# A change to a kernel

A Trainium2 kernel in raw Bass. Each change is traced through the code before it is run; then its result is given, and at the end why.

## The inputs

The reference program's inputs, by name, type and shape:

~~~text
x: float32 [64, 128, 384]
adj: float32 [64, 128, 128]
L0_gnn_W_left: float32 [2, 384, 384]
L0_gnn_W_right: float32 [2, 384, 384]
L0_gnn_W_lin: float32 [2, 384, 384]
L0_gnn_b_lin: float32 [2, 384]
L0_gnn_ln_a: float32 [2, 384]
L0_gnn_ln_b: float32 [2, 384]
L1_gnn_Wq: float32 [384, 384]
L1_gnn_Wk: float32 [384, 384]
L1_gnn_Wv: float32 [384, 384]
L1_gnn_bv: float32 [384]
L1_gnn_Wo: float32 [384, 384]
L1_gnn_bo: float32 [384]
~~~

## The kernel

This version passes the check below. Parts that the changes do not touch are left out, as marked.

~~~python
from contextlib import ExitStack
import concourse.bass as bass
from concourse import mybir
from concourse.alu_op_type import AluOpType as ALU
ACT = mybir.ActivationFunctionType
F32 = mybir.dt.float32
F16 = mybir.dt.float16
AX = mybir.AxisListType.X
P = 128
BU = 2
COLS = BU * P
HEADS = 12
GROUPS = 4
# ... lines 14 to 19 left out
class Unit:
    def __init__(self, n, half, parity):
        self.n, self.half, self.parity = n, half, parity
    @property
    def first(self):
        return isinstance(self.n, int) and self.n == 0
def even(k):
# ... lines 27 to 50 stand in the diff
    HC = H // P
    D = H // HEADS
    UNITS = N // BU
    LOOPS = (UNITS - 2) // 2
    assert UNITS == 2 * LOOPS + 2 and HC * GROUPS == HEADS and D * GROUPS == P
# ... lines 56 to 60 left out
    out_u = out.rearrange("(u b) s h -> u s b h", b=BU)
    with ExitStack() as ctx:
        def sb(name, shape, dt=F32):
            return ctx.enter_context(nc.sbuf_tensor(name, shape, dt))
        def sem(name):
            return ctx.enter_context(nc.semaphore(name))
# ... lines 67 to 85 left out
        lin = sb("lin", [P, BU, H + 1])
# ... lines 87 to 103 left out
        x1 = sb("x1", [P, BU, H])
# ... lines 105 to 110 left out
        probs = sb("probs", [P, BU, HEADS, P])
# ... lines 112 to 118 left out
        prob_scale = sb("prob_scale", [P, BU, HEADS])
# ... lines 120 to 127 left out
        result = sb("result", [P, BU, H])
        x_loaded = [sem(f"x_loaded{p}") for p in range(2)]
        adj_loaded = [sem(f"adj_loaded{p}") for p in range(2)]
        weight_loaded = [sem(f"weight_loaded{k}") for k in range(3)]
        rows_loaded = sem("rows_loaded")
        weight_hi_ready = sem("weight_hi_ready")
        weight_ready = sem("weight_ready")
# ... lines 135 to 149 stand in the diff
        att_ready = Steps(sem("att_ready"), ["layer0", "layer1"])
        var_ready = Steps(sem("var_ready"), ["layer0", "layer1", "x1"])
        root_ready = Steps(sem("root_ready"), ["layer0", "layer1", "x1"])
        coef_ready = Steps(sem("coef_ready"), ["layer0", "layer1", "x1"])
        hT_ready = Steps(sem("hT_ready"), ["hi", "lo"])
        affine_step = Steps(sem("affine_step"), ["scaled", "shifted"])
# ... lines 156 to 165 stand in the diff
        residual_ready = Steps(sem("residual_ready"), ["residual"])
# ... lines 167 to 173 stand in the diff
        result_ready = Steps(sem("result_ready"), ["result"])
        result_stored = sem("result_stored")
        l1_own = Steps(sem("l1_own"), ["nonzero0", "live0", "nonzero1", "live1", "inverse0", "inverse1",
                                       "stats2", "moments2"])
        def loads(unit):
            return 16 * unit.half + 16
        def bank0(use, a=0, b=512):
            return psum[:, l0.bank(use), a:b]
        def bank1(use, a=0, b=512):
            return psum[:, l1.bank(use), a:b]
        block = ctx.enter_context(nc.Block())
        @block.sync
        def _(sp):
            def load_x(p, n):
# ... lines 188 to 201 stand in the diff
                if w >= 3:
                    sp.wait_ge(weight_ready, w - 2)
                sp.dma_start(stage[:, w % 3, :], weights[:, w]).then_inc(weight_loaded[w % 3], 16)
                if w == 1:
                    sp.dma_start(row[:, :, :], rows.partition_broadcast(P)).then_inc(rows_loaded, 16)
                    sp.dma_start(ln_col[:, :, :], cols).then_inc(rows_loaded, 16)
# ... lines 208 to 220 stand in the diff
            def bank_free(banks, unit, use):
# ... lines 222 to 231 stand in the diff
                    for n, (lh, rh) in enumerate(((0, 0), (0, 1), (1, 0))):
                        last = pe.matmul(o, lhs(lh, t), rhs(rh, t), start=(t == 0 and n == 0),
                                         stop=(t == terms - 1 and n == 2))
# ... lines 235 to 237 left out
            def transpose_rows(banks, unit, uses, source, extra=None):
                for k, use in enumerate(uses):
# ... lines 240 to 247 left out
                    last.then_inc(banks.filled.sem, 1)
            def l0_xT(u):
                pe.wait_ge(x_loaded[u.parity], loads(u))
                pe.wait_ge(adj_loaded[u.parity], loads(u))
                transpose_rows(l0, u, ("xT0", "xT1"), x_nat[:, u.parity], adj_nat[:, u.parity])
            def l0_m(u, l, c):
                if c == 0 and l == 0:
                    pe.wait_ge(l0.act_took.sem, l0.act_took.at(u, "xT1"))
                    pe.wait_ge(l0.dve_took.sem, l0.dve_took.at(u, "xT1"))
# ... lines 257 to 265 left out
            def l0_lin(u, l, b):
                use = f"lin{l}_{b}"
                bank_free(l0, u, use)
                split_product(bank0(use, 0, H), lambda h, t: hT_half[h][:, t, b * P:(b + 1) * P],
                              lambda h, t: w_half[h][:, LIN[l], t, :], HC).then_inc(l0.filled.sem, 1)
            def l0_u(u, l):
                use = f"u{l}"
                pe.wait_ge(l0.act_took.sem, l0.act_took.at(u, f"m{l}_2"))
                pe.wait_ge(l0.dve_took.sem, l0.dve_took.at(u, f"m{l}_2"))
# ... lines 275 to 281 left out
                last.then_inc(l0.filled.sem, 1)
            def l0_ctx(u, l):
                pe.wait_ge(att_ready.sem, att_ready.at(u, f"layer{l}"))
                pe.wait_ge(l0.dve_took.sem, l0.dve_took.at(u, f"lin{l}_1"))
                for b in range(BU):
                    use = f"ctx{l}_{b}"
                    bank_free(l0, u, use)
# ... lines 289 to 295 stand in the diff
                pe.wait_ge(x1_ready.sem, x1_ready.at(u, "x1"))
                transpose_rows(l1, u, ("xT0", "xT1"), x1)
            def l1_qk(u, c):
                if c == 0:
                    pe.wait_ge(l1.act_took.sem, l1.act_took.at(u, "xT1"))
                    pe.wait_ge(l1.dve_took.sem, l1.dve_took.at(u, "xT1"))
# ... lines 302 to 307 left out
                last.then_inc(l1.filled.sem, 1)
            def l1_s(u, b):
                if b == 0:
                    pe.wait_ge(l1.act_took.sem, l1.act_took.at(u, "qk2"))
                    pe.wait_ge(l1.dve_took.sem, l1.dve_took.at(u, "qk2"))
                for g0 in (0, 2):
                    for g in (g0, g0 + 1):
                        bank_free(l1, u, f"s{b}_{g}")
                    for c in range(HC):
                        for n, (lh, rh) in enumerate(((0, 0), (0, 1), (1, 0))):
                            for g in (g0, g0 + 1):
# ... lines 319 to 324 left out
                                if c == HC - 1 and n == 2:
                                    mm.then_inc(l1.filled.sem, 1)
            def l1_v(u, b):
                use = f"v{b}"
                bank_free(l1, u, use)
# ... lines 330 to 336 stand in the diff
                    for k in range(4):
                        last = pe.transpose(bank1(use, k * P, (k + 1) * P), probs[:, b, 4 * c + k, :], ident[:, :])
                    last.then_inc(l1.filled.sem, 1)
            def l1_oT(u, b):
                use = f"oT{b}"
                pe.wait_ge(l1.act_took.sem, l1.act_took.at(u, f"pT{b}_{HC - 1}"))
                if b == 0:
                    pe.wait_ge(l1.dve_took.sem, l1.dve_took.at(u, "v1"))
# ... lines 345 to 351 left out
                last.then_inc(l1.filled.sem, 1)
            def l1_y(u, b):
                use = f"y{b}"
                pe.wait_ge(l1.act_took.sem, l1.act_took.at(u, f"oT{b}"))
                pe.wait_ge(l1.dve_took.sem, l1.dve_took.at(u, f"oT{b}"))
# ... lines 357 to 392 stand in the diff
            for l in range(2):
                pe.wait_ge(weight_ready, LIN[l])
                for c in range(HC):
                    l0_m(a, l, c)
                pe.wait_ge(weight_ready, LIN[l] + 1)
                l0_lin(a, l, 0)
                l0_u(a, l)
                l0_lin(a, l, 1)
# ... lines 401 to 411 stand in the diff
                l1_qk(b, c)
            l1_s(b, 0)
# ... lines 414 to 425 stand in the diff
                return t[:, 2 * k:2 * k + n, :].rearrange("p c n -> p (c n)")
            def weight_high(w):
# ... lines 428 to 430 left out
            def l0_xT(u):
                act.wait_ge(l0.filled.sem, l0.filled.at(u, "xT0"))
                act.activation(flat(hT_hi, 0, 2), bank0("xT0"), ACT.Copy).then_inc(l0.act_took.sem, 1)
                act.wait_ge(l0.filled.sem, l0.filled.at(u, "xT1"))
                act.activation(flat(hT_hi, 1, 1), bank0("xT1", 0, COLS), ACT.Copy)
                act.activation(adjT[:, :, :].rearrange("p b n -> p (b n)"), bank0("xT1", COLS), ACT.Copy)\
                   .then_inc(l0.act_took.sem, 1)
            def l0_m(u, l, c):
                act.wait_ge(l0.filled.sem, l0.filled.at(u, f"m{l}_{c}"))
                act.activation(m_hi[:, c].rearrange("p s n -> p (s n)"), bank0(f"m{l}_{c}"), ACT.Copy)\
                   .then_inc(l0.act_took.sem, 1)
            def l0_exp(u, l):
                act.wait_ge(scores_ready.sem, scores_ready.at(u, f"layer{l}"))
                act.activation(expT[:, :, :], scoreT[:, :, :], ACT.Exp, scale=1.0 / (W_SCALE * TEMPER))\
                   .then_inc(exp_ready.sem, 1)
            def l0_norm(u, l):
                act.wait_ge(coef_ready.sem, coef_ready.at(u, f"layer{l}"))
# ... lines 448 to 454 stand in the diff
                    for c in range(2 * k, min(2 * k + 2, HC)):
                        last = act.activation(h_T[:, c, :], bank0(use, c % 2 * COLS, (c % 2 + 1) * COLS), ACT.Relu,
                                              bias=ln_col[:, 1, c:c + 1], scale=ln_col[:, 0, c:c + 1])
                    last.then_inc(l0.act_took.sem, 1)
            def l0_x1(u):
                act.wait_ge(coef_ready.sem, coef_ready.at(u, "x1"))
                for b in range(BU):
                    last = act.activation(x1[:, b, :], y[:, b, :], ACT.Identity,
                                          bias=ln_shift[:, b:b + 1], scale=ln_scale[:, b:b + 1])
                last.then_inc(x1_ready.sem, 1)
            def l1_xT(u):
                for k, use in enumerate(("xT0", "xT1")):
                    n = 2 - k
                    act.wait_ge(l1.filled.sem, l1.filled.at(u, use))
                    act.activation(flat(xT_hi, k, n), bank1(use, 0, n * COLS), ACT.Copy).then_inc(l1.act_took.sem, 1)
            def l1_qk(u, c):
                act.wait_ge(l1.filled.sem, l1.filled.at(u, f"qk{c}"))
                act.activation(qk_hi[:, c].rearrange("p s n -> p (s n)"), bank1(f"qk{c}"), ACT.Copy)\
                   .then_inc(l1.act_took.sem, 1)
# ... lines 474 to 483 stand in the diff
                    act.wait_ge(l1.filled.sem, l1.filled.at(u, f"pT{b}_{c}"))
                    act.activation(probsT[:, b, 4 * c:4 * c + 4, :].rearrange("p k n -> p (k n)"),
                                   bank1(f"pT{b}_{c}"), ACT.Copy).then_inc(l1.act_took.sem, 1)
            def l1_oT(u, b):
                act.wait_ge(l1.filled.sem, l1.filled.at(u, f"oT{b}"))
                act.activation(oT_hi[:, b].rearrange("p c n -> p (c n)"), bank1(f"oT{b}", 0, H), ACT.Copy)\
                   .then_inc(l1.act_took.sem, 1)
            def l1_result(u):
                act.wait_ge(coef2_ready.sem, coef2_ready.at(u, "y2"))
                if not u.first:
                    act.wait_ge(result_stored, 16 * u.n)
                for b in range(BU):
# ... lines 496 to 528 stand in the diff
            a = even(0)
            l0_xT(a)
            for c in range(HC):
                l0_m(a, 0, c)
            for w in range(3, 6):
                weight_high(w)
            l0_exp(a, 0)
            l0_norm(a, 0)
            l0_hT(a)
            for c in range(HC):
                l0_m(a, 1, c)
# ... lines 540 to 563 stand in the diff
                return t[:, 2 * k:2 * k + n, :].rearrange("p c n -> p (c n)")
            def weight_low(w):
                dve.wait_ge(weight_hi_ready, w + 1)
                dve.scalar_tensor_tensor(out=w_lo[:, w].rearrange("p c n -> p (c n)"), in0=stage[:, w % 3, :],
                                         scalar=W_SCALE, in1=w_hi[:, w].rearrange("p c n -> p (c n)"),
                                         op0=ALU.mult, op1=ALU.subtract).then_inc(weight_ready, 1)
            def low_half(banks, unit, use, lo, hi, n):
                dve.wait_ge(banks.act_took.sem, banks.act_took.at(unit, use))
                dve.tensor_tensor(lo, psum[:, banks.bank(use), 0:n], hi, ALU.subtract)\
                   .then_inc(banks.dve_took.sem, 1)
            def l0_xT(u):
                for k, use in enumerate(("xT0", "xT1")):
                    low_half(l0, u, use, flat(hT_lo, k, 2 - k), flat(hT_hi, k, 2 - k), (2 - k) * COLS)
            def l0_m(u, l, c):
                low_half(l0, u, f"m{l}_{c}", m_lo[:, c].rearrange("p s n -> p (s n)"),
                         m_hi[:, c].rearrange("p s n -> p (s n)"), 2 * COLS)
            def l0_lin(u, l, b):
                dve.wait_ge(l0.filled.sem, l0.filled.at(u, f"lin{l}_{b}"))
                dve.tensor_tensor(lin[:, b, 0:H], bank0(f"lin{l}_{b}", 0, H), row[:, B_LIN[l], :], ALU.add)\
                   .then_inc(l0.dve_took.sem, 1)
            def l0_scores(u, l):
# ... lines 585 to 593 left out
            def l0_att(u, l):
                dve.wait_ge(exp_ready.sem, exp_ready.at(u, f"layer{l}"))
                dve.tensor_tensor(attT[:, :, :], expT[:, :, :], adjT[:, :, :], ALU.mult).then_inc(att_ready.sem, 1)
            def l0_stats(u, l):
# ... lines 598 to 611 left out
            def l0_coef(u, l):
# ... lines 613 to 621 left out
            def l0_hT(u):
                dve.wait_ge(l0.act_took.sem, l0.act_took.at(u, "hT1"))
                dve.tensor_copy(hT_hi[:, :, :], h_T[:, :, :]).then_inc(hT_ready.sem, 1)
                dve.wait_ge(hT_ready.sem, hT_ready.at(u, "hi"))
                dve.tensor_tensor(hT_lo[:, :, :], h_T[:, :, :], hT_hi[:, :, :], ALU.subtract)\
                   .then_inc(hT_ready.sem, 1)
            def l0_y(u):
# ... lines 629 to 639 left out
            def l0_y_coef(u):
                dve.wait_ge(root_ready.sem, root_ready.at(u, "x1"))
                dve.tensor_copy(ln_scale[:, :], root[:, :])
                dve.scalar_tensor_tensor(out=ln_shift[:, :], in0=moments[:, :, 0], scalar=-1.0, in1=root[:, :],
                                         op0=ALU.mult, op1=ALU.mult).then_inc(coef_ready.sem, 1)
# ... lines 645 to 647 left out
            def l1_qk(u, c):
                low_half(l1, u, f"qk{c}", qk_lo[:, c].rearrange("p s n -> p (s n)"),
                         qk_hi[:, c].rearrange("p s n -> p (s n)"), 2 * COLS)
            def l1_scores(u, b):
                if b == 0:
                    dve.wait_ge(adj_loaded[u.parity], loads(u))
                bias = adj_nat[:, u.parity, b, :].unsqueeze(1).to_broadcast([P, HC, P])
                for g in range(GROUPS):
                    use = f"s{b}_{g}"
                    dve.wait_ge(l1.filled.sem, l1.filled.at(u, use))
                    dve.scalar_tensor_tensor(out=probs[:, b, g * HC:(g + 1) * HC, :],
# ... lines 659 to 664 stand in the diff
                dve.tensor_reduce(minimum[:, b, :], probs[:, b, :, :], AX, ALU.min)\
                   .then_inc(extrema_ready.sem, 1)
                dve.wait_ge(extrema_ready.sem, extrema_ready.at(u, f"graph{b}"))
# ... lines 668 to 673 left out
            def l1_prob_scale(u, b):
                dve.wait_ge(probs_ready.sem, probs_ready.at(u, f"graph{b}"))
                dve.reciprocal(inverse_sum[:, b, :], prob_sum[:, b, :]).then_inc(l1_own.sem, 1)
                dve.wait_ge(l1_own.sem, l1_own.at(u, f"inverse{b}"))
                dve.scalar_tensor_tensor(out=prob_scale[:, b, :], in0=live[:, b, :], scalar=1.0 / W_SCALE,
                                         in1=inverse_sum[:, b, :], op0=ALU.mult, op1=ALU.mult)\
                   .then_inc(prob_scale_ready.sem, 1)
            def l1_v(u, b):
                dve.wait_ge(l1.filled.sem, l1.filled.at(u, f"v{b}"))
                dve.tensor_tensor(v[:, b, :], bank1(f"v{b}", 0, H), row[:, BV, :], ALU.add)\
                   .then_inc(l1.dve_took.sem, 1)
            def l1_oT(u, b):
                low_half(l1, u, f"oT{b}", oT_lo[:, b].rearrange("p c n -> p (c n)"),
                         oT_hi[:, b].rearrange("p c n -> p (c n)"), H)
            def l1_y(u, b):
                if b == 0:
                    dve.wait_ge(residual_ready.sem, residual_ready.at(u, "residual"))
                dve.wait_ge(l1.filled.sem, l1.filled.at(u, f"y{b}"))
                dve.scalar_tensor_tensor(out=y2[:, b, :], in0=bank1(f"y{b}", 0, H), scalar=1.0 / W_SCALE,
                                         in1=residual[:, b, :], op0=ALU.mult, op1=ALU.add)\
                   .then_inc(l1.dve_took.sem, 1)
            def l1_stats(u):
                dve.wait_ge(l1.dve_took.sem, l1.dve_took.at(u, "y1"))
# ... lines 697 to 702 left out
                   .then_inc(var2_ready.sem, 1)
            def l1_coef(u):
# ... lines 705 to 751 stand in the diff
            dve.wait_ge(rows_loaded, 32)
            for r in (*B_LIN, BV):
                last = dve.tensor_scalar(row[:, r, :], row[:, r, :], W_SCALE, None, ALU.mult)
# ... lines 755 to 757 left out
            l0_xT(a)
            for c in range(HC):
                l0_m(a, 0, c)
            for w in range(3, 6):
# ... lines 762 to 767 stand in the diff
                        weight_low(w)
                l0_lin(a, l, 0)
                l0_scores(a, l)
# ... lines 771 to 786 stand in the diff
            for g in range(BU):
                l1_scores(b, g)
                l1_extrema(b, g)
            l1_v(b, 0)
# ... lines 791 to 802 stand in the diff
                pool.wait_ge(l0.act_took.sem, l0.act_took.at(u, "xT1"))
                pool.tensor_tensor(side_mask[:, :, 0, :], adjT[:, :, :],
                                   tri_left[:, :].unsqueeze(1).to_broadcast([P, BU, P]), ALU.mult)
                pool.tensor_tensor(side_mask[:, :, 1, :], adj_nat[:, u.parity, :, :],
                                   tri_right[:, :].unsqueeze(1).to_broadcast([P, BU, P]), ALU.mult)\
                    .then_inc(masks_ready.sem, 1)
            def l0_root(u, l):
                pool.wait_ge(var_ready.sem, var_ready.at(u, f"layer{l}"))
# ... lines 811 to 817 stand in the diff
                pool.wait_ge(affine_step.sem, affine_step.at(u, "scaled"))
                pool.tensor_tensor(shifted[:, :, :], scaled[:, :, :],
                                   row[:, LN_B1:LN_B1 + 1, :].to_broadcast([P, BU, H]), ALU.add)\
                    .then_inc(affine_step.sem, 1)
            def l0_y_root(u):
                pool.wait_ge(var_ready.sem, var_ready.at(u, "x1"))
                pool.tensor_tensor(root[:, :], spread[:, :], minus_half_power[:, :], ALU.pow)\
                    .then_inc(root_ready.sem, 1)
            def l1_residual(u):
                pool.wait_ge(x1_ready.sem, x1_ready.at(u, "x1"))
                if not u.first:
                    pool.wait_ge(l1.dve_took.sem, l1.dve_took.at(u, "y1", back=1))
                pool.tensor_tensor(residual[:, :, :], x1[:, :, :],
                                   row[:, BO:BO + 1, :].to_broadcast([P, BU, H]), ALU.add)\
                    .then_inc(residual_ready.sem, 1)
            def l1_scale_probs(u, b):
# ... lines 834 to 854 stand in the diff
            pool.memset(half_power[:, :], 0.5)
            pool.memset(minus_half_power[:, :], -0.5).then_inc(const_set, 1)
# ... lines 857 to 864 left out
            a = even(0)
            pool.wait_ge(rows_ready, 1)
            pool.wait_ge(adj_loaded[a.parity], loads(a))
# ... lines 868 to 883 stand in the diff
    import numpy as np
    import concourse.bacc as bacc
# ... lines 886 to 888 left out
    H = x.shape[-1]
    HC = H // 128
# ... lines 891 to 906 left out
~~~

## The check

Each version is built for the chip and then run in the instruction-level simulator with its race detector on. The run must end, and the outputs must be finite and agree with the reference within bounds. A version can fail by a data race, a semaphore race, a deadlock, NaN or inf, wrong values, a read of memory that it has not written, or a refusal by the build. The simulator fills memory that was never written with NaN and refuses most reads of bytes that still belong to an earlier tile. The race detector takes semaphore waits and drains, with what follows from them, as order. Queue order serves between TensorE's matmuls and transposes, except in the row-tile case below; on another engine it does not order a compute instruction's write after an earlier compute instruction's read, whatever the distance. It also counts as data races, when nothing orders them, two engines on one PSUM bank and 32-partition quadrant, reads included; two matmuls from different row tiles of one tiling mode into one bank and quadrant; and two Pool instructions in which different Q7 cores both read or both write the same 16 partitions, the cores being counted from each operand's start partition. A wait on an engine's compute instruction covers its earlier compute instructions. Most reads of SBUF or PSUM bytes last written under another tensor's name are refused, padding included.

## Change 1, to the kernel above

~~~diff
--- before.py
+++ after.py
@@ -27,24 +27,27 @@
     return Unit(2 * k, k, 0)
 def odd(k):
     return Unit(2 * k + 1, k, 1)
+def following(unit):
+    return even(unit.half + 1) if unit.parity else odd(unit.half)
 class Steps:
     def __init__(self, sem, names):
         self.sem, self.names = sem, names
     def at(self, unit, name, back=0):
         return (unit.n - back) * len(self.names) + self.names.index(name) + 1
 class Banks:
-    def __init__(self, first, uses, by_act, by_dve, filled, act_took, dve_took):
-        self.first, self.uses = first, uses
+    def __init__(self, uses, by_act, by_dve, filled, act_took, dve_took):
+        self.banks, uses = uses, list(uses)
+        self.uses = uses
         self.filled = Steps(filled, uses)
         self.act_took = Steps(act_took, [u for u in uses if by_act(u)])
         self.dve_took = Steps(dve_took, [u for u in uses if by_dve(u)])
+        self.readers = [self.act_took, self.dve_took]
     def bank(self, use):
-        return self.first + self.uses.index(use) % 4
+        return self.banks[use]
     def before(self, use):
-        k = self.uses.index(use)
-        if k >= 4:
-            return self.uses[k - 4], 0
-        return [other for j, other in enumerate(self.uses) if j % 4 == k][-1], 1
+        same = [other for other in self.uses if self.banks[other] == self.banks[use]]
+        k = same.index(use)
+        return same[k - 1], int(k == 0)
 def graph_net_kernel(nc, x, adj, weights, rows, cols, out):
     N, S, H = x.shape
     assert S == P and H % P == 0
@@ -135,15 +138,16 @@
         const_set = sem("const_set")
         consts_ready = sem("consts_ready")
         rows_ready = sem("rows_ready")
+        layer_banks = (("m{}_0", 0), ("m{}_1", 1), ("m{}_2", 2), ("lin{}_0", 3), ("u{}", 0), ("lin{}_1", 1),
+                       ("ctx{}_0", 2), ("ctx{}_1", 3))
         l0 = Banks(
-            0,
-            ["xT0", "xT1"]
-            + [s for l in range(2) for s in (
-                [f"m{l}_0", f"m{l}_1", f"m{l}_2", f"lin{l}_0", f"u{l}", f"lin{l}_1", f"ctx{l}_0", f"ctx{l}_1"]
-                + (["hT0", "hT1"] if l == 0 else []))],
-            lambda u: u[0] in "xmhc",
+            {"xT0": 0, "xT1": 1, **{use.format(0): bank for use, bank in layer_banks},
+             "hT0": 0, "hT1": 1, **{use.format(1): bank for use, bank in layer_banks}},
+            lambda u: u[0] in "xmh",
             lambda u: u[0] in "xmluc",
             sem("l0_filled"), sem("l0_act_took"), sem("l0_dve_took"))
+        normed = Steps(sem("normed"), ["ctx0_0", "ctx0_1", "ctx1_0", "ctx1_1"])
+        l0.readers.append(normed)
         masks_ready = Steps(sem("masks_ready"), ["masks"])
         scores_ready = Steps(sem("scores_ready"), ["layer0", "layer1"])
         exp_ready = Steps(sem("exp_ready"), ["layer0", "layer1"])
@@ -156,10 +160,10 @@
         x1_ready = Steps(sem("x1_ready"), ["x1"])
         l0_own = Steps(sem("l0_own"), [f"{s}{l}" for l in range(2) for s in ("stats", "spread", "scale")]
                        + ["y", "ystats", "ymoments"])
+        l1_uses = ["xT0", "xT1", "qk0", "qk1", "qk2"] + [f"s{b}_{g}" for b in range(BU) for g in range(GROUPS)] \
+            + ["v0", "v1"] + [f"pT{b}_{c}" for b in range(BU) for c in range(HC)] + ["oT0", "oT1", "y0", "y1"]
         l1 = Banks(
-            4,
-            ["xT0", "xT1", "qk0", "qk1", "qk2"] + [f"s{b}_{g}" for b in range(BU) for g in range(GROUPS)]
-            + ["v0", "v1"] + [f"pT{b}_{c}" for b in range(BU) for c in range(HC)] + ["oT0", "oT1", "y0", "y1"],
+            {use: 4 + k % 4 for k, use in enumerate(l1_uses)},
             lambda u: u[0] in "xqpo",
             lambda u: u[0] in "xqsvoy",
             sem("l1_filled"), sem("l1_act_took"), sem("l1_dve_took"))
@@ -167,7 +171,7 @@
         extrema_ready = Steps(sem("extrema_ready"), ["graph0", "graph1"])
         probs_ready = Steps(sem("probs_ready"), ["graph0", "graph1"])
         prob_scale_ready = Steps(sem("prob_scale_ready"), ["graph0", "graph1"])
-        probs_scaled = Steps(sem("probs_scaled"), ["graph0", "graph1"])
+        probs_scaled = [Steps(sem(f"probs_scaled{b}"), [f"graph{b}"]) for b in range(BU)]
         var2_ready = Steps(sem("var2_ready"), ["y2"])
         root2_ready = Steps(sem("root2_ready"), ["y2"])
         coef2_ready = Steps(sem("coef2_ready"), ["y2"])
@@ -188,14 +192,16 @@
                 sp.dma_start(x_nat[:, p, :, :], x_u[n]).then_inc(x_loaded[p], 16)
             def load_adj(p, n):
                 sp.dma_start(adj_nat[:, p, :, :], adj_u[n]).then_inc(adj_loaded[p], 16)
-            def phase(a, b, load):
-                if load:
-                    sp.wait_ge(coef_ready.sem, coef_ready.at(b, "x1"))
-                    load_x(1 - a.parity, a.n + 1)
-                    sp.wait_ge(l1.dve_took.sem, l1.dve_took.at(b, "s1_3"))
-                    load_adj(1 - a.parity, a.n + 1)
-                sp.wait_ge(result_ready.sem, result_ready.at(b, "result"))
-                sp.dma_start(out_u[b.n], result[:, :, :]).then_inc(result_stored, 16)
+            def store(c):
+                sp.wait_ge(result_ready.sem, result_ready.at(c, "result"))
+                sp.dma_start(out_u[c.n], result[:, :, :]).then_inc(result_stored, 16)
+            def phase(a, b, c):
+                sp.wait_ge(coef_ready.sem, coef_ready.at(b, "x1"))
+                load_x(1 - a.parity, a.n + 1)
+                if c is not None:
+                    store(c)
+                sp.wait_ge(l1.dve_took.sem, l1.dve_took.at(b, "s1_3"))
+                load_adj(1 - a.parity, a.n + 1)
             load_x(0, 0)
             load_adj(0, 0)
             for w in range(MATS):
@@ -208,13 +214,13 @@
                 if w == 2:
                     load_x(1, 1)
                     load_adj(1, 1)
-            phase(odd(0), even(0), True)
+            phase(odd(0), even(0), None)
             with sp.Fori(0, LOOPS - 1) as i:
-                phase(even(i + 1), odd(i), True)
-                phase(odd(i + 1), even(i + 1), True)
-            phase(even(LOOPS), odd(LOOPS - 1), True)
-            phase(odd(LOOPS), even(LOOPS), False)
-            phase(None, odd(LOOPS), False)
+                phase(even(i + 1), odd(i), even(i))
+                phase(odd(i + 1), even(i + 1), odd(i))
+            phase(even(LOOPS), odd(LOOPS - 1), even(LOOPS - 1))
+            for c in (odd(LOOPS - 1), even(LOOPS), odd(LOOPS)):
+                store(c)
             sp.wait_ge(result_stored, 16 * UNITS)
         @block.tensor
         def _(pe):
@@ -222,10 +228,9 @@
                 old, back = banks.before(use)
                 if back and unit.first:
                     return
-                if old in banks.act_took.names:
-                    pe.wait_ge(banks.act_took.sem, banks.act_took.at(unit, old, back))
-                if old in banks.dve_took.names:
-                    pe.wait_ge(banks.dve_took.sem, banks.dve_took.at(unit, old, back))
+                for took in banks.readers:
+                    if old in took.names:
+                        pe.wait_ge(took.sem, took.at(unit, old, back))
             def split_product(o, lhs, rhs, terms):
                 last = None
                 for t in range(terms):
@@ -289,7 +294,7 @@
                     pe.matmul(bank0(use, 0, H + 1), attT[:, b, :], lin[:, b, :], start=True,
                               stop=True).then_inc(l0.filled.sem, 1)
             def l0_hT(u):
-                pe.wait_ge(l0.act_took.sem, l0.act_took.at(u, "ctx0_1"))
+                pe.wait_ge(normed.sem, normed.at(u, "ctx0_1"))
                 pe.wait_ge(l0.dve_took.sem, l0.dve_took.at(u, "ctx0_1"))
                 transpose_rows(l0, u, ("hT0", "hT1"), z)
             def l1_xT(u):
@@ -330,7 +335,7 @@
                 split_product(bank1(use, 0, H), lambda h, t: xT_half[h][:, t, b * P:(b + 1) * P],
                               lambda h, t: w_half[h][:, WV, t, :], HC).then_inc(l1.filled.sem, 1)
             def l1_pT(u, b):
-                pe.wait_ge(probs_scaled.sem, probs_scaled.at(u, f"graph{b}"))
+                pe.wait_ge(probs_scaled[b].sem, probs_scaled[b].at(u, f"graph{b}"))
                 for c in range(HC):
                     use = f"pT{b}_{c}"
                     bank_free(l1, u, use)
@@ -357,36 +362,49 @@
                 bank_free(l1, u, use)
                 split_product(bank1(use, 0, H), lambda h, t: oT_half[h][:, b, t, :],
                               lambda h, t: w_half[h][:, WO, t, :], HC).then_inc(l1.filled.sem, 1)
-            def phase(a, b):
-                l0_xT(a)
+            def phase(a, b, c, more=True):
                 l0_m(a, 0, 0)
+                if c is not None:
+                    l1_pT(c, 0)
                 l0_m(a, 0, 1)
+                if c is not None:
+                    l1_pT(c, 1)
+                l0_m(a, 0, 2)
+                if c is not None:
+                    l1_oT(c, 0)
+                    l1_oT(c, 1)
+                l0_lin(a, 0, 0)
+                if c is not None:
+                    l1_y(c, 0)
+                    l1_y(c, 1)
                 l1_xT(b)
-                l0_m(a, 0, 2)
+                l0_u(a, 0)
                 l1_qk(b, 0)
-                l0_lin(a, 0, 0)
-                l1_qk(b, 1)
-                l0_u(a, 0)
-                l1_qk(b, 2)
                 l0_lin(a, 0, 1)
                 l0_ctx(a, 0)
+                l1_qk(b, 1)
+                l1_qk(b, 2)
+                l0_hT(a)
                 l1_s(b, 0)
+                l0_m(a, 1, 0)
                 l1_s(b, 1)
-                l0_hT(a)
+                l0_m(a, 1, 1)
+                l0_m(a, 1, 2)
                 l1_v(b, 0)
-                l1_v(b, 1)
-                for c in range(HC):
-                    l0_m(a, 1, c)
                 l0_lin(a, 1, 0)
                 l0_u(a, 1)
                 l0_lin(a, 1, 1)
-                l1_pT(b, 0)
+                l1_v(b, 1)
                 l0_ctx(a, 1)
-                l1_pT(b, 1)
-                l1_oT(b, 0)
-                l1_oT(b, 1)
-                l1_y(b, 0)
-                l1_y(b, 1)
+                if more:
+                    l0_xT(following(a))
+            def l1_end(c):
+                l1_pT(c, 0)
+                l1_pT(c, 1)
+                l1_oT(c, 0)
+                l1_oT(c, 1)
+                l1_y(c, 0)
+                l1_y(c, 1)
             pe.wait_ge(consts_ready, 1)
             a = even(0)
             l0_xT(a)
@@ -401,11 +419,15 @@
                 l0_ctx(a, l)
                 if l == 0:
                     l0_hT(a)
+            l0_xT(odd(0))
             pe.wait_ge(weight_ready, MATS)
-            phase(odd(0), even(0))
-            with pe.Fori(0, LOOPS) as i:
-                phase(even(i + 1), odd(i))
-                phase(odd(i + 1), even(i + 1))
+            phase(odd(0), even(0), None)
+            with pe.Fori(0, LOOPS - 1) as i:
+                phase(even(i + 1), odd(i), even(i))
+                phase(odd(i + 1), even(i + 1), odd(i))
+            phase(even(LOOPS), odd(LOOPS - 1), even(LOOPS - 1))
+            phase(odd(LOOPS), even(LOOPS), odd(LOOPS - 1), more=False)
+            l1_end(even(LOOPS))
             b = odd(LOOPS)
             l1_xT(b)
             for c in range(HC):
@@ -414,12 +436,7 @@
             l1_s(b, 1)
             l1_v(b, 0)
             l1_v(b, 1)
-            l1_pT(b, 0)
-            l1_pT(b, 1)
-            l1_oT(b, 0)
-            l1_oT(b, 1)
-            l1_y(b, 0)
-            l1_y(b, 1)
+            l1_end(b)
         @block.scalar
         def _(act):
             def flat(t, k, n):
@@ -448,7 +465,7 @@
                 for b in range(BU):
                     act.activation(z[:, b, :], bank0(f"ctx{l}_{b}", 0, H), ACT.Identity,
                                    bias=ln_shift[:, b:b + 1], scale=ln_scale[:, b:b + 1])\
-                       .then_inc(l0.act_took.sem, 1)
+                       .then_inc(normed.sem, 1)
             def l0_hT(u):
                 for k, use in enumerate(("hT0", "hT1")):
                     act.wait_ge(l0.filled.sem, l0.filled.at(u, use))
@@ -474,10 +491,10 @@
             def l1_exp(u, b, part):
                 if part == 0:
                     act.wait_ge(extrema_ready.sem, extrema_ready.at(u, f"graph{b}"))
-                for k in range(6 * part, 6 * part + 6):
+                for k in range(3 * part, 3 * part + 3):
                     last = act.activation(probs[:, b, k, :], probs[:, b, k, :], ACT.Exp,
                                           bias=minus_max[:, b, k:k + 1], accum_out=prob_sum[:, b, k:k + 1])
-                if part == 1:
+                if part == 3:
                     last.then_inc(probs_ready.sem, 1)
             def l1_pT(u, b):
                 for c in range(HC):
@@ -496,33 +513,48 @@
                     last = act.activation(result[:, b, :], y2[:, b, :], ACT.Identity,
                                           bias=ln_shift2[:, b:b + 1], scale=root2[:, b:b + 1])
                 last.then_inc(result_ready.sem, 1)
-            def phase(a, b):
-                l0_xT(a)
+            def phase(a, b, c, more=True):
                 l0_m(a, 0, 0)
+                l0_norm(b, 1)
+                if c is not None:
+                    l1_pT(c, 0)
                 l0_m(a, 0, 1)
+                if c is not None:
+                    l1_pT(c, 1)
+                l0_m(a, 0, 2)
+                if c is not None:
+                    l1_oT(c, 0)
+                    l1_oT(c, 1)
+                l0_x1(b)
                 l1_xT(b)
-                l0_m(a, 0, 2)
+                l0_exp(a, 0)
                 l1_qk(b, 0)
+                if c is not None:
+                    l1_result(c)
                 l1_qk(b, 1)
-                l0_exp(a, 0)
+                l0_norm(a, 0)
                 l1_qk(b, 2)
-                l0_norm(a, 0)
                 l0_hT(a)
+                l0_m(a, 1, 0)
                 l1_exp(b, 0, 0)
-                l0_m(a, 1, 0)
+                l0_m(a, 1, 1)
                 l1_exp(b, 0, 1)
-                l0_m(a, 1, 1)
+                l1_exp(b, 0, 2)
+                l0_m(a, 1, 2)
+                l1_exp(b, 0, 3)
                 l1_exp(b, 1, 0)
-                l0_m(a, 1, 2)
                 l1_exp(b, 1, 1)
                 l0_exp(a, 1)
-                l1_pT(b, 0)
-                l0_norm(a, 1)
-                l1_pT(b, 1)
-                l1_oT(b, 0)
-                l1_oT(b, 1)
-                l0_x1(a)
-                l1_result(b)
+                l1_exp(b, 1, 2)
+                l1_exp(b, 1, 3)
+                if more:
+                    l0_xT(following(a))
+            def l1_end(c):
+                l1_pT(c, 0)
+                l1_pT(c, 1)
+                l1_oT(c, 0)
+                l1_oT(c, 1)
+                l1_result(c)
             for w in range(3):
                 weight_high(w)
             act.wait_ge(rows_loaded, 32)
@@ -540,24 +572,24 @@
             for w in range(6, MATS):
                 weight_high(w)
             l0_exp(a, 1)
-            l0_norm(a, 1)
-            l0_x1(a)
-            phase(odd(0), even(0))
-            with act.Fori(0, LOOPS) as i:
-                phase(even(i + 1), odd(i))
-                phase(odd(i + 1), even(i + 1))
+            l0_xT(odd(0))
+            phase(odd(0), even(0), None)
+            with act.Fori(0, LOOPS - 1) as i:
+                phase(even(i + 1), odd(i), even(i))
+                phase(odd(i + 1), even(i + 1), odd(i))
+            phase(even(LOOPS), odd(LOOPS - 1), even(LOOPS - 1))
+            phase(odd(LOOPS), even(LOOPS), odd(LOOPS - 1), more=False)
             b = odd(LOOPS)
+            l0_norm(b, 1)
+            l1_end(even(LOOPS))
+            l0_x1(b)
             l1_xT(b)
             for c in range(HC):
                 l1_qk(b, c)
             for g in range(BU):
-                l1_exp(b, g, 0)
-                l1_exp(b, g, 1)
-            l1_pT(b, 0)
-            l1_pT(b, 1)
-            l1_oT(b, 0)
-            l1_oT(b, 1)
-            l1_result(b)
+                for part in range(4):
+                    l1_exp(b, g, part)
+            l1_end(b)
         @block.vector
         def _(dve):
             def flat(t, k, n):
@@ -659,6 +691,11 @@
                                              in0=bank1(use, 0, H).rearrange("p (c n) -> p c n", c=HC),
                                              scalar=SCALE / (W_SCALE * W_SCALE), in1=bias,
                                              op0=ALU.mult, op1=ALU.add).then_inc(l1.dve_took.sem, 1)
+            def l1_scale_probs(u, b):
+                dve.wait_ge(prob_scale_ready.sem, prob_scale_ready.at(u, f"graph{b}"))
+                dve.tensor_tensor(probs[:, b, :, :], probs[:, b, :, :],
+                                  prob_scale[:, b, :].unsqueeze(2).to_broadcast([P, HEADS, P]), ALU.mult)\
+                   .then_inc(probs_scaled[b].sem, 1)
             def l1_extrema(u, b):
                 dve.wait_ge(l1.dve_took.sem, l1.dve_took.at(u, f"s{b}_3"))
                 dve.tensor_reduce(minus_max[:, b, :], probs[:, b, :, :], AX, ALU.max, negate=True)
@@ -705,47 +742,59 @@
                 dve.wait_ge(root2_ready.sem, root2_ready.at(u, "y2"))
                 dve.scalar_tensor_tensor(out=ln_shift2[:, :], in0=moments2[:, :, 0], scalar=-1.0, in1=root2[:, :],
                                          op0=ALU.mult, op1=ALU.mult).then_inc(coef2_ready.sem, 1)
-            def phase(a, b):
-                l0_xT(a)
+            def phase(a, b, c, more=True):
+                l0_coef(b, 1)
                 l0_m(a, 0, 0)
                 l0_m(a, 0, 1)
+                l0_m(a, 0, 2)
+                if c is not None:
+                    l1_oT(c, 0)
+                    l1_oT(c, 1)
+                l0_y(b)
+                l0_lin(a, 0, 0)
+                l0_y_coef(b)
+                if c is not None:
+                    l1_y(c, 0)
+                    l1_y(c, 1)
+                    l1_stats(c)
                 l1_xT(b)
-                l0_m(a, 0, 2)
+                l0_scores(a, 0)
+                if c is not None:
+                    l1_coef(c)
+                l0_att(a, 0)
                 l1_qk(b, 0)
-                l0_lin(a, 0, 0)
-                l1_qk(b, 1)
-                l0_scores(a, 0)
-                l1_qk(b, 2)
-                l0_att(a, 0)
                 l0_lin(a, 0, 1)
                 l0_stats(a, 0)
+                l1_qk(b, 1)
+                l0_coef(a, 0)
+                l1_qk(b, 2)
+                l0_hT(a)
                 l1_scores(b, 0)
-                l0_coef(a, 0)
+                l0_m(a, 1, 0)
                 l1_extrema(b, 0)
                 l1_scores(b, 1)
-                l0_hT(a)
-                l1_v(b, 0)
-                l1_v(b, 1)
-                l0_m(a, 1, 0)
-                l1_extrema(b, 1)
                 l0_m(a, 1, 1)
                 l0_m(a, 1, 2)
+                l1_extrema(b, 1)
+                l1_v(b, 0)
+                l0_lin(a, 1, 0)
                 l1_prob_scale(b, 0)
-                l0_lin(a, 1, 0)
                 l0_scores(a, 1)
                 l0_lin(a, 1, 1)
+                l0_att(a, 1)
+                l1_v(b, 1)
+                l0_stats(a, 1)
+                if more:
+                    l0_xT(following(a))
                 l1_prob_scale(b, 1)
-                l0_att(a, 1)
-                l0_stats(a, 1)
-                l0_coef(a, 1)
-                l1_oT(b, 0)
-                l1_oT(b, 1)
-                l1_y(b, 0)
-                l0_y(a)
-                l1_y(b, 1)
-                l0_y_coef(a)
-                l1_stats(b)
-                l1_coef(b)
+                l1_scale_probs(b, 1)
+            def l1_end(c):
+                l1_oT(c, 0)
+                l1_oT(c, 1)
+                l1_y(c, 0)
+                l1_y(c, 1)
+                l1_stats(c)
+                l1_coef(c)
             dve.memset(lin[:, :, H:H + 1], W_SCALE)
             for w in range(3):
                 weight_low(w)
@@ -762,6 +811,8 @@
                 weight_low(w)
             for l in range(2):
                 if l == 1:
+                    l0_coef(a, 0)
+                    l0_hT(a)
                     for c in range(HC):
                         l0_m(a, 1, c)
                     for w in range(6, MATS):
@@ -771,16 +822,18 @@
                 l0_lin(a, l, 1)
                 l0_att(a, l)
                 l0_stats(a, l)
-                l0_coef(a, l)
-                if l == 0:
-                    l0_hT(a)
-            l0_y(a)
-            l0_y_coef(a)
-            phase(odd(0), even(0))
-            with dve.Fori(0, LOOPS) as i:
-                phase(even(i + 1), odd(i))
-                phase(odd(i + 1), even(i + 1))
+            l0_xT(odd(0))
+            phase(odd(0), even(0), None)
+            with dve.Fori(0, LOOPS - 1) as i:
+                phase(even(i + 1), odd(i), even(i))
+                phase(odd(i + 1), even(i + 1), odd(i))
+            phase(even(LOOPS), odd(LOOPS - 1), even(LOOPS - 1))
+            phase(odd(LOOPS), even(LOOPS), odd(LOOPS - 1), more=False)
             b = odd(LOOPS)
+            l0_coef(b, 1)
+            l1_end(even(LOOPS))
+            l0_y(b)
+            l0_y_coef(b)
             l1_xT(b)
             for c in range(HC):
                 l1_qk(b, c)
@@ -791,12 +844,8 @@
             l1_v(b, 1)
             l1_prob_scale(b, 0)
             l1_prob_scale(b, 1)
-            l1_oT(b, 0)
-            l1_oT(b, 1)
-            l1_y(b, 0)
-            l1_y(b, 1)
-            l1_stats(b)
-            l1_coef(b)
+            l1_scale_probs(b, 1)
+            l1_end(b)
         @block.gpsimd
         def _(pool):
             def l0_masks(u):
@@ -811,7 +860,7 @@
                 pool.tensor_tensor(root[:, :], moments[:, :, 1], half_power[:, :], ALU.pow)\
                     .then_inc(root_ready.sem, 1)
             def l0_affine(u):
-                pool.wait_ge(l0.act_took.sem, l0.act_took.at(u, "ctx1_1"))
+                pool.wait_ge(normed.sem, normed.at(u, "ctx1_1"))
                 pool.tensor_tensor(scaled[:, :, :], z[:, :, :],
                                    row[:, LN_A1:LN_A1 + 1, :].to_broadcast([P, BU, H]), ALU.mult)\
                     .then_inc(affine_step.sem, 1)
@@ -834,21 +883,21 @@
                 pool.wait_ge(prob_scale_ready.sem, prob_scale_ready.at(u, f"graph{b}"))
                 pool.tensor_tensor(probs[:, b, :, :], probs[:, b, :, :],
                                    prob_scale[:, b, :].unsqueeze(2).to_broadcast([P, HEADS, P]), ALU.mult)\
-                    .then_inc(probs_scaled.sem, 1)
+                    .then_inc(probs_scaled[b].sem, 1)
             def l1_root(u):
                 pool.wait_ge(var2_ready.sem, var2_ready.at(u, "y2"))
                 pool.tensor_tensor(root2[:, :], variance2[:, :], minus_half_power[:, :], ALU.pow)\
                     .then_inc(root2_ready.sem, 1)
-            def phase(a, b):
+            def phase(a, b, c):
+                l0_affine(b)
+                l0_y_root(b)
                 l0_masks(a)
+                if c is not None:
+                    l1_root(c)
                 l1_residual(b)
                 l0_root(a, 0)
                 l1_scale_probs(b, 0)
-                l1_scale_probs(b, 1)
                 l0_root(a, 1)
-                l0_affine(a)
-                l0_y_root(a)
-                l1_root(b)
             pool.memset(ident[:, :], 0.0)
             pool.memset(tri_left[:, :], 1.0)
             pool.memset(tri_right[:, :], 1.0)
@@ -868,16 +917,19 @@
             l0_masks(a)
             l0_root(a, 0)
             l0_root(a, 1)
-            l0_affine(a)
-            l0_y_root(a)
-            phase(odd(0), even(0))
-            with pool.Fori(0, LOOPS) as i:
-                phase(even(i + 1), odd(i))
-                phase(odd(i + 1), even(i + 1))
+            pool.wait_ge(adj_loaded[1], 16)
+            phase(odd(0), even(0), None)
+            with pool.Fori(0, LOOPS - 1) as i:
+                phase(even(i + 1), odd(i), even(i))
+                phase(odd(i + 1), even(i + 1), odd(i))
+            phase(even(LOOPS), odd(LOOPS - 1), even(LOOPS - 1))
+            phase(odd(LOOPS), even(LOOPS), odd(LOOPS - 1))
             b = odd(LOOPS)
+            l0_affine(b)
+            l1_root(even(LOOPS))
+            l0_y_root(b)
             l1_residual(b)
             l1_scale_probs(b, 0)
-            l1_scale_probs(b, 1)
             l1_root(b)
 def kernel(x, adj, L0_gnn_W_left, L0_gnn_W_right, L0_gnn_W_lin, L0_gnn_b_lin, L0_gnn_ln_a, L0_gnn_ln_b,
            L1_gnn_Wq, L1_gnn_Wk, L1_gnn_Wv, L1_gnn_bv, L1_gnn_Wo, L1_gnn_bo):
~~~

### Trace

1. The hunks, in order.
- `following(unit)` is new. `Banks` takes a use-to-bank dict, `before` uses the previous use of the same bank, and `readers` is a list.
- `l0` moves to an explicit map of banks 0-3. ctx leaves `act_took` for the new semaphore `normed`. `l1` keeps banks 4-7. `probs_scaled` becomes two semaphores.
- SP: `store(c)` comes one phase later, between `load_x` and `load_adj`.
- PE, ScalarE, VectorE and Pool: three units overlap (a in layer 0, b starting layer 1, c finishing it). On PE and ScalarE `l0_xT` of the next unit ends the phase, and `l0_norm(b,1)`, affine, y and x1 move into the next phase.
- `l1_exp` has four parts of 3 heads. VectorE scales `probs[:,1]`.
- The loops run LOOPS-1 times with peeled phases and new tails. Pool adds `wait_ge(adj_loaded[1], 16)`.

2. Bank map. Bank 0 holds xT0, m0_0, u0, hT0, m1_0, u1. Bank 1 holds xT1, m0_1, lin0_1, hT1, m1_1, lin1_1. Bank 2 holds m0_2, ctx0_0, m1_2, ctx1_0. Bank 3 holds lin0_0, ctx0_1, lin1_0, ctx1_1. `same[k-1]` with k=0 gives the last entry, back 1. For l1, `4 + k % 4` equals the old rule; bank 4 ends in y1 (index 24), bank 5 in oT0, bank 6 in oT1, bank 7 in y0.

3. Do the step counts still match issue order? PE fills l0 as m0_0, m0_1, m0_2, lin0_0, u0, lin0_1, ctx0, hT, m1, lin1_0, u1, lin1_1, ctx1, then xT of the next unit, which is the dict order. ScalarE's l0 takes are m0, hT, m1, xT. `normed` gets norm(b,1) (values 4·b.n+3 and +4) before norm(a,0) (4·a.n+1 and +2). `coef_ready` and `root_ready` run layer1(b), x1(b), layer0(a). l1 runs pT, oT, y of c and then xT, qk, s, v of b on every engine. Each order agrees with its name list.

4. Can ScalarE and another engine meet in a ctx bank? VectorE's stats read ctx and ScalarE's norm waits `coef_ready` after them. PE's m0_2(a) waits both `normed` and `dve_took` of ctx1_0(b) through `banks.readers`; lin0_0 does so for ctx1_1. xT and m banks are read by ScalarE, then by VectorE after `act_took`. Every pair is ordered.

5. Early xT(a+1) writes `hT_hi`, `hT_lo` and `adjT`. Could att(a,1) still read `adjT`? PE's `l0_ctx(a, 1)` waits `att_ready` before PE issues that xT, and ScalarE waits its `filled`. Reads of `hT` by m1 and lin1 are earlier matmuls of the in-order PE. Masks(a) read `adjT` before scores, which precede att. `side_mask` is rewritten only after `act_took` xT1, hence after scores(·,1). The overlap is ordered.

6. `z`, `ln_scale`, `moments`. norm(b,1) rewrites `z` after PE's hT(b), since ScalarE's hT(b) waited on its fill. norm(a,0) follows coef(a,0) on VectorE, behind l0_y(b), which consumes the affine result (its wait is in lines left out and unchanged). y_coef(b) rewrites `ln_scale` after norm(b,1), through affine. coef(a,0) rewrites it after x1(b), because VectorE's `l1_xT(b)` waits `act_took` that ScalarE raises after x1(b). stats(a,1) and the delayed coef(a,1) have only l0_xT, prob_scale and scale_probs between them, none using `moments` or `root`.

7. Loads. x(a+1) goes where x(b) was, after `coef_ready(b,"x1")`, behind l0_y(b). adj(a+1) follows s1_3(b). PE needs both only at the phase's end. With i=0 the loads are units 3 and 4; the peeled `even(LOOPS)` phase loads 2·LOOPS+1, the last unit. Thresholds 16·half+16 stay in step, one load outstanding per semaphore. Pool's wait for 16 on `adj_loaded[1]` is met by load 1; load 3 comes after s1_3 of unit 1.

8. Deadlock, a middle phase's first half. VectorE coef(b,1) needs Pool's root of layer 1, issued last in the previous phase. ScalarE does m0_0(a), norm(b,1), pT(c,0), m0_1, pT(c,1), m0_2, oT(c), x1(b). PE's m0_2 waits norm(b,1), which stands behind m0_0 only. VectorE does m0, oT(c), y(b), lin0_0, y_coef, y(c), stats(c), xT(b). Pool does affine(b), y_root(b), masks(a), root(c), residual(b). Residual(b) waits y1 of c; y(c) needs only residual(c) from a phase before. No cycle.

9. Second half. PE: xT(b), u0, qk0, lin0_1, ctx0, qk1, qk2, hT, s0, m1_0, s1, m1_1, m1_2. ScalarE: exp(a,0), qk0, result(c), qk1, norm(a,0), qk2, hT. VectorE: scores, coef(c), att, qk0, lin0_1, stats, qk1, coef(a,0), qk2, hT, scores(b,0), m1_0, extrema. Result(c) needs coef(c), whose root2 follows masks(a) on Pool. PE's s(b,1) needs the s0 takes, which follow hT on VectorE. ScalarE's exp(b,1,0) needs extrema 1, behind VectorE's m1_2, which ScalarE took earlier. exp(a,1) needs scores(a,1), which needs probs_ready 0 from exp part 3 of graph 0, already issued. It drains.

10. Split scaling. Pool writes `probs[:,0]`, VectorE `probs[:,1]` after its own `prob_scale_ready` wait. PE waits each semaphore at n+1. Before scores(b) rewrite `probs`, VectorE waits `filled` of s, which PE issues after pT(c). `prob_scale` and `live` are freed by the same chain. Parts 0..3 cover entries 0-2, 3-5, 6-8, 9-11 of `probs[:, b]`, and part 3 alone increments. All operands are SBUF.

11. Layer 1 reuse. `v`, `probsT` and `oT_hi` for c are read by PE before xT(b), so v(b) and later writes follow. `y2` and `root2` are rewritten after ScalarE's earlier result, which precedes its next oT. `result` waits 16·n; stores n-1 and before are issued by SP without needing result n. `residual` waits y1 back 1.

12. Ends. Unit 0: VectorE's coef and hT moved to l=1, still before m1. PE, ScalarE and VectorE each issue xT(odd(0)) once before the phase, and `more=False` drops it in the last. Tail: Pool affine(b), root(even), y_root(b), residual matches VectorE's coef(b,1), l1_end, y(b), y_coef. SP stores odd(LOOPS-1), even(LOOPS), odd(LOOPS); UNITS stores in total.

13. No fault stands. The riskiest new access is the early write of `adjT` and `hT_hi` for unit a+1, closed by PE's `att_ready` wait in `l0_ctx(a, 1)` ahead of that transpose. The forecast is a pass, with residual doubt over the waits in lines left out.

Verdict before the run: it passes the check (chance of passing: 85 in 100).

### Result

The version passed the check.

## Why change 1 passed

A near version deadlocked:

~~~text
DeadlockException: Deadlock detected!
simulate(): machine quiescent with 26 timeline(s) still parked — deadlock:
  core 0 I-3820: parked on SemWait { wait: SyncWait { sync_type: semaphore, id: 113, ant_name: Some("l0_filled"), wait_mode: sem_ge_imm, wait_value: Some(23), wait_reg: None }, receive_overhead_ns: 8 }
  core 0 I-4595: parked on SemWait { wait: SyncWait { sync_type: semaphore, id: 114, ant_name: Some("l0_act_took"), wait_mode: sem_ge_imm, wait_value: Some(15), wait_reg: None }, receive_overhead_ns: 7 }
[cut]
~~~

From that version to this one:

~~~diff
--- before.py
+++ after.py
@@ -42,4 +42,5 @@
         self.act_took = Steps(act_took, [u for u in uses if by_act(u)])
         self.dve_took = Steps(dve_took, [u for u in uses if by_dve(u)])
+        self.readers = [self.act_took, self.dve_took]
     def bank(self, use):
         return self.banks[use]
@@ -143,7 +144,9 @@
             {"xT0": 0, "xT1": 1, **{use.format(0): bank for use, bank in layer_banks},
              "hT0": 0, "hT1": 1, **{use.format(1): bank for use, bank in layer_banks}},
-            lambda u: u[0] in "xmhc",
+            lambda u: u[0] in "xmh",
             lambda u: u[0] in "xmluc",
             sem("l0_filled"), sem("l0_act_took"), sem("l0_dve_took"))
+        normed = Steps(sem("normed"), ["ctx0_0", "ctx0_1", "ctx1_0", "ctx1_1"])
+        l0.readers.append(normed)
         masks_ready = Steps(sem("masks_ready"), ["masks"])
         scores_ready = Steps(sem("scores_ready"), ["layer0", "layer1"])
@@ -226,8 +229,7 @@
                 if back and unit.first:
                     return
-                if old in banks.act_took.names:
-                    pe.wait_ge(banks.act_took.sem, banks.act_took.at(unit, old, back))
-                if old in banks.dve_took.names:
-                    pe.wait_ge(banks.dve_took.sem, banks.dve_took.at(unit, old, back))
+                for took in banks.readers:
+                    if old in took.names:
+                        pe.wait_ge(took.sem, took.at(unit, old, back))
             def split_product(o, lhs, rhs, terms):
                 last = None
@@ -293,5 +295,5 @@
                               stop=True).then_inc(l0.filled.sem, 1)
             def l0_hT(u):
-                pe.wait_ge(l0.act_took.sem, l0.act_took.at(u, "ctx0_1"))
+                pe.wait_ge(normed.sem, normed.at(u, "ctx0_1"))
                 pe.wait_ge(l0.dve_took.sem, l0.dve_took.at(u, "ctx0_1"))
                 transpose_rows(l0, u, ("hT0", "hT1"), z)
@@ -464,5 +466,5 @@
                     act.activation(z[:, b, :], bank0(f"ctx{l}_{b}", 0, H), ACT.Identity,
                                    bias=ln_shift[:, b:b + 1], scale=ln_scale[:, b:b + 1])\
-                       .then_inc(l0.act_took.sem, 1)
+                       .then_inc(normed.sem, 1)
             def l0_hT(u):
                 for k, use in enumerate(("hT0", "hT1")):
@@ -859,5 +861,5 @@
                     .then_inc(root_ready.sem, 1)
             def l0_affine(u):
-                pool.wait_ge(l0.act_took.sem, l0.act_took.at(u, "ctx1_1"))
+                pool.wait_ge(normed.sem, normed.at(u, "ctx1_1"))
                 pool.tensor_tensor(scaled[:, :, :], z[:, :, :],
                                    row[:, LN_A1:LN_A1 + 1, :].to_broadcast([P, BU, H]), ALU.mult)\
~~~

The weak place is counting by order. `l0_xT(following(a))` now runs before `l0_norm` of unit a's layer 1, which moved into the next phase. `Steps.at` assumes increments arrive in name order. `normed` gives ctx its own semaphore, so ScalarE's `act_took` increments (m0, hT, m1, then the next xT) stay in list order.

The near version kept ctx in `act_took`, giving 14 names per unit. Before `l0_xT(odd(0))`, ScalarE had made 12 increments for unit 0, because ctx1_0 and ctx1_1 were still to come. Unit 1's xT raised the count only to 14. `act_took.at(u, "xT0")` is 14 + 1 = 15, the printed `l0_act_took` wait, likely VectorE's `low_half`. PE's `l0_m` needs 16 for xT1 before filling m0_0. That fill is 20 + 3 = 23, the printed `l0_filled` wait, likely ScalarE's `l0_m`, which stands before the two missing norm increments. PE waits on ScalarE and ScalarE on PE.

The deciding rule comes from the code: `at` counts increments in list order. With `normed`, `act_took` has 10 names, so unit 1's xT reaches exactly 11 and 12. `banks.readers`, `l0_hT` and `l0_affine` wait on `normed`, keeping the ctx bank and `z` guarded.

On a chip. No chip run of this version is shown, and a pass in the simulator leaves that open.

The trace in hindsight. Step 3 decided it: it matched each engine's issue order to its name list and gave `normed` its values, 4·b.n+3 and +4 before 4·a.n+1 and +2. Step 4 found the ctx banks still guarded through `banks.readers`. Step 13 names the early `adjT` and `hT_hi` write as riskiest; its order holds, but the near version broke on the count that step 3 closed. Step 6 relies on a wait in lines left out, as it says; steps 8 and 9 also pass over waits inside left-out bodies. The pass settles those doubts for the simulated run only.

To carry over. When work for the next unit moves ahead of a late step of the current one, and waits are computed from a name list's position, check that every engine's increments on each semaphore still arrive in list order, and that a step split off keeps its bank and buffer waits.
